# A change to a kernel

A Trainium2 kernel in raw Bass. Each change is traced through the code before it is run; then its result is given, and at the end why.

## The inputs

From the reference program:

~~~python
kernel_name = 'mk_adaln_attn_ffn_d1_seqx_r4_2db937'
~~~

The reference program's inputs, by name, type and shape:

~~~text
x: float32 [32, 64, 1024]
cond_128: float32 [32, 128]
fside_S_0: float32 [64]
L0_cond_W0: float32 [128, 128]
L0_cond_b0: float32 [128]
L0_cond_W1: float32 [128, 128]
L0_cond_b1: float32 [128]
L0_cond_W2: float32 [128, 8]
L0_cond_b2: float32 [8]
L0_cond_weight: float32 [8, 64, 64, 1]
L0_cond_bias_k: float32 [8, 64]
L0_attn_w_attn: float32 [3072, 1024]
L0_attn_w_proj: float32 [1024, 1024]
L0_attn_adapter_wte: float32 [10, 1024]
L0_attn_gating: float32 [1]
L0_cond2_weight: float32 [64, 16, 9]
L0_cond2_c_weight: float32 [64, 128]
L0_ffn_W_base: float32 [1024, 1024]
L0_ffn_b_base: float32 [1024]
L0_ffn_W_router: float32 [8, 1024]
L0_ffn_A: float32 [8, 16, 1024]
L0_ffn_B: float32 [8, 1024, 16]
~~~

## The kernel

This version passes the check below. Parts that the changes do not touch are left out, as marked.

~~~python
from contextlib import ExitStack
import numpy as np
import concourse.bass as bass
from concourse import mybir
F32 = mybir.dt.float32
F32R = mybir.dt.float32r
U32 = mybir.dt.uint32
ALU = mybir.AluOpType
ACT = mybir.ActivationFunctionType
AX = mybir.AxisListType.X
ds = bass.ds
P = 128
NB, NC, L = 32, 64, 1024
TOK = NB * NC
HD = 32
GH = P // HD
NG = L // P
UT = 512
NU = TOK // UT
UB = UT // NC
UP = UB // 2
KC = L // P
NP = NB // 2
NA = 10
# ... lines 25 to 27 left out
TAPS, CG = 9, 16
KW = 2 * NC + 2 * NA
PH = 8
CONV = NC // CG
NF = L + NE * RANK + NE
HALF, KH = L // 2, KC // 2
NJ = NP // 2
NPROD = 7
A11, S1, A22, S2, A12, S4, S3, A21 = range(8)
# ... lines 37 to 39 left out
HIDDEN = NE * RANK + NE
# ... lines 41 to 48 left out
def wait(eng, sem, value):
    if not isinstance(value, int) or value > 0:
        eng.wait_ge(sem, value)
def split_passes(hi_l, lo_l, hi_r, lo_r):
    return ((hi_l, hi_r), (hi_l, lo_r), (lo_l, hi_r))
# ... lines 54 to 63 left out
def mixing(nc, ctx, d, psum, z, z_f, z_raw, ctx_dram, aggb_dram, first_weights, places):
    wst, whi, wlo, whi_f, w_first, w_hi, w_lo = first_weights
    tiny_at, small_at, aggT_at, x_at, aggb_at = places
    bank = [psum[:, 512 * i:512 * (i + 1)] for i in range(8)]
    small_bank, turned_bank, agg_psum = bank[7], bank[3], bank[5:7]
    def sem(name):
        return ctx.enter_context(nc.semaphore(name))
# ... lines 71 to 92 left out
    NX = len(x_at)
# ... lines 94 to 117 left out
    x_in = [sem(f"m_x_in{j}") for j in range(NX)]
# ... lines 119 to 133 left out
    class Sync:
        def load_x(sp, i):
            if i >= NX:
                sp.wait_ge(z_mm, i - NX + 1)
            sp.dma_start(xbuf[i % NX][:], d["x"][2 * i:2 * i + 2].rearrange("b c l -> (b c) l")).then_inc(x_in[i % NX], 16)
        def load_w(sp, x):
            sp.dma_start(wst[:, :, x, :], d["wqkvT"][0][:, :, x, :]).then_inc(w_first[x], 16)
        def begin(sp):
# ... lines 142 to 145 left out
            sp.dma_start(ident[:], d["ident"][0:NB, 0:NB]).then_inc(consts, 16)
# ... lines 147 to 157 left out
            for u in range(1, NU):
                sp.dma_start(aggb[u][:], aggb_dram[:, u * UT:(u + 1) * UT].broadcast_to([P, UT])).then_inc(aggb_in[u], 16)
            Sync.load_w(sp, Q_)
    class Tensor:
        def begin(pe):
            pe.wait_ge(mlp_in, 16)
            pe.matmul(small_bank[:, 0:NB], w0, condT, start=True, stop=True).then_inc(mlp_mm, 1)
            pe.matmul(turned_bank[0:NB, 2 * NB:2 * NB + NC], condT, cwT, start=True, stop=True).then_inc(ctx_mm, 1)
            pe.wait_ge(mlp_act, 1)
            pe.matmul(small_bank[:, 64:64 + NB], w1, h0[:], start=True, stop=True).then_inc(mlp_mm, 1)
# ... lines 168 to 171 left out
            pe.matmul(small_bank[0:NB, 128:128 + NM], ones[0:1, 0:NB], b2[:], start=False, stop=True).then_inc(mlp_mm, 1)
# ... lines 173 to 176 left out
            pe.matmul(small_bank[0:NB, 256:256 + NC], attT[:], biask[:], start=True, stop=True).then_inc(aggb_mm, 1)
            pe.wait_ge(att_spread, 1)
            for n in range(OB):
                for b in range(2):
                    mm = pe.matmul(agg_psum[n // 2][NC * b:NC * (b + 1), 256 * (n % 2):256 * (n % 2 + 1)],
                                   mixw[:, n * NC:(n + 1) * NC], att_sel[:, b, :, :].rearrange("p o i -> p (o i)"),
                                   start=True, stop=True)
                if n % 2:
                    mm.then_inc(agg_mm, 1)
# ... lines 186 to 189 left out
        def mix(pe, i):
            for q in range(2):
                pe.wait_ge(agg_copied[q], 2 if i < UP else 4)
            pe.wait_ge(x_in[i % NX], 16 * (i // NX + 1))
            wait(pe, z_sum, i - 1)
            for c in range(KC):
                mm = pe.matmul(slot_bank(i, c // 4)[:, (c % 4) * P:(c % 4 + 1) * P], xbuf[i % NX][:, c * P:(c + 1) * P],
                               aggT[:, i, :, :].rearrange("p b o -> p (b o)"), start=True, stop=True)
            mm.then_inc(z_mm, 1)
    class Scalar:
        def begin(act):
            for n, (h, b) in enumerate(((h0, b0), (h1, b1))):
                act.wait_ge(mlp_mm, n + 1)
                act.activation(h[:], small_bank[:, 64 * n:64 * n + NB], ACT.Gelu, bias=b[:, 0:1]).then_inc(mlp_act, 1)
# ... lines 204 to 206 left out
            act.activation(attT[:], turned_bank[0:NM, 0:NB], ACT.Copy).then_inc(attT_copied, 1)
            act.wait_ge(aggb_mm, 1)
            act.wait_ge(aggb_spread, 1)
            act.activation(aggb_rows[:], small_bank[0:NB, 256:256 + NC], ACT.Copy).then_inc(aggb_copied, 1)
# ... lines 211 to 222 left out
        def high(act, i):
            act.wait_ge(z_sum, i + 1)
            act.activation(z_place(z, i, 0), raw_place(i), ACT.Copy).then_inc(z_hi, 1)
    class Vector:
        def begin(dve):
# ... lines 228 to 230 left out
            dve.tensor_tensor(ctx_bias[:], turned_bank[0:NB, 2 * NB:2 * NB + NC], fside[:], ALU.add).then_inc(ctx_set, 1)
            dve.wait_ge(mlp_mm, 3)
            dve.reduce_max(stat[:, 0:1], small_bank[0:NB, 128:128 + NM], AX).then_inc(soft, 1)
            dve.wait_ge(soft, 1)
            dve.tensor_scalar(att[:], small_bank[0:NB, 128:128 + NM], stat[:, 0:1], None, ALU.subtract).then_inc(soft, 1)
# ... lines 236 to 263 left out
        def add(dve, i):
# ... lines 265 to 267 left out
            if i % 2 == 0:
                dve.tensor_tensor(raw_place(i), psum[:, 0:1024].rearrange("p (c t) -> p c t", t=P),
                                  bias.broadcast_to([P, KC, P]), ALU.add).then_inc(z_sum, 1)
            else:
                for half in range(2):
                    add = dve.tensor_tensor(raw_place(i)[:, 4 * half:4 * half + 4, :],
                                            slot_bank(i, half).rearrange("p (c t) -> p c t", t=P),
                                            bias.broadcast_to([P, 4, P]), ALU.add)
                add.then_inc(z_sum, 1)
        def low(dve, i):
            dve.wait_ge(z_hi, i + 1)
            dve.tensor_tensor(z_place(z, i, 1), raw_place(i), z_place(z_f, i, 0), ALU.subtract).then_inc(z_lo, 1)
# ... lines 280 to 282 left out
def program(nc, d, psum, z, zbase, y_dram, x1_dram, w_forms, ctx_dram, aggb_dram, weights, out):
    wst, whi, wlo, whi_f, w_first, w_in, w_hi, w_lo = weights
    bank = [psum[:, 512 * i:512 * (i + 1)] for i in range(8)]
    with ExitStack() as ctx:
        def sem(name):
            return ctx.enter_context(nc.semaphore(name))
# ... lines 289 to 295 left out
        wform = [at(f"wform{i}", place, [P, 2, KH, HALF], F32R)
                 for i, place in enumerate([zbase + FORM * i for i in (0, 1, 2, 3, 6, 7)] + [wide_at])]
        PART = KH * P * 4
        act_hi = [at(f"act_hi{f}", acts_at + 2 * PART * f, [P, KH, P], F32R) for f in range(8)]
        act_lo = [at(f"act_lo{f}", acts_at + 2 * PART * f + PART, [P, KH, P], F32R) for f in range(8)]
# ... lines 301 to 304 left out
        w12 = at("w12", spare_at + PART, [P, HALF])
        u2 = at("u2", spare_at + 2 * PART, [P, 2, HALF])
# ... lines 307 to 315 left out
        both = Space(nc, "", adapters.at)
        ident = both.take("ident", [P, P])
        bbase = both.take("bbase", [P, L])
        toep = both.take("toep", [P, CONV, 2, P])
        iota = both.take("iota", [P, NE])
        x8 = both.take("x8", [P, 2 * CONV, L // PH + 1])
# ... lines 322 to 353 left out
        x1 = sb("x1", [P, 2, L])
        xn = sb("xn", [P, 2, L])
        loraB = sb("loraB", [P, 3, HALF])
        loraBlo = at("loraBlo", loraB.manual_sbuf_range[0], [P, 3, HALF], F32R)
        loraBhi = sb("loraBhi", [P, 3, HALF], F32R)
        wh = sb("wh", [P, KC, 2, HIDDEN])
        wh_both = at("wh_both", wh.manual_sbuf_range[0], [P, KC, 2, HIDDEN], F32R)
        x8 = [x8, sb("x8_next", [P, 2 * CONV, L // PH + 1])]
# ... lines 362 to 368 left out
        hwThi = at("hwThi", staged_at + 4 * PART + 2 * P * 4, [P, 2, P], F32R)
        hwTlo = at("hwTlo", staged_at + 4 * PART + 4 * P * 4, [P, 2, P], F32R)
        assert attn.at <= nc.sbuf_usable_end and pairs.at <= nc.sbuf_usable_end
        bS, bY, bQ, bK, bV = bank[0:4], bank[4], bank[5], bank[6], bank[7]
        bAT, bPT, bAD = bS[0], bS[1:3], bS[3]
        SW = 2 * P
        score_slots = psum[:, 0:2 * UP * SW].rearrange("p (j c) -> p j c", c=SW)
        AKT, AVS = 2 * P, 3 * P
# ... lines 377 to 383 stand in the diff
        cleared = sem("a_cleared")
        wte_hi = sem("a_wte_hi")
        wte_lo = sem("a_wte_lo")
# ... lines 387 to 423 left out
        y_copied = sem("a_y_copied")
# ... lines 425 to 434 left out
        wform_in = [sem(f"f_wform_in{i}") for i in range(NPROD)]
# ... lines 436 to 444 left out
        x_in = [sem(f"f_x_in{t}") for t in range(2)]
        act_summed = sem("f_act_summed")
        act_hi_set = sem("f_act_hi")
        act_set = sem("f_act_set")
        prod = sem("f_prod")
# ... lines 450 to 452 left out
        u21_set = sem("f_u21")
        w12_set = sem("f_w12")
        row1_set = sem("f_row1")
        row2_set = sem("f_row2")
        xn_set = sem("f_xn_set")
        x1_out = [sem(f"f_x1_out{t}") for t in range(2)]
        x8_in = [sem(f"f_x8_in{t}") for t in range(2)]
        conv_mm = sem("f_conv_mm")
        conv_set = sem("f_conv_set")
# ... lines 462 to 471 left out
        stored = [sem(f"f_stored{t}") for t in range(2)]
        def place(t):
            return t.manual_sbuf_range[0]
        parts, ctx_out, z_mm, z_sum, z_lo = mixing(
# ... lines 476 to 480 left out
        mix_sync, mix_clear, mix_tensor, mix_scalar, mix_vector = parts
# ... lines 482 to 484 left out
        def last(g):
            return isinstance(g, int) and g == NG - 1
        def refill(g, u):
            return u == NU - 1 and not last(g)
        def y_bank(m):
            return bY if m < NG * NU - 1 else bS[3]
        def prep_at(n):
            g, u = n // NU, n % NU
            if n == NG * NU - 2:
                return NPREP - 1
# ... lines 495 to 500 stand in the diff
        def ffn(G):
            return G >= NJ
# ... lines 503 to 509 stand in the diff
            return (A11, A22, S1, A12, S2, S4, S3) if G else (A11, S1, A22, A12, S2, S4, S3)
        def form_count(order, f, G):
            return sum(len(order(i)) for i in range(G)) + order(G).index(f) + 1
# ... lines 513 to 515 left out
        def _(sp):
            mix_sync.begin(sp)
            mix_sync.load_x(sp, 4)
            for dst, src in ((wte, "wteT"), (cosT, "cos"), (sinT, "sin"), (mask, "mask"), (ident, "ident"),
                             (gate, "gate"), (asel, "asel"), (amask, "amask"), (afold, "afold"), (alow, "alow")):
                sp.dma_start(dst[:], d[src]).then_inc(consts, 16)
            mix_sync.load_w(sp, V_)
            for i in range(5, NP):
                mix_sync.load_x(sp, i)
            sp.wait_ge(z_mm, NP)
            for dst, src in ((iota, "iota"), (bbase, "bbase"), (toep, "toep")):
                sp.dma_start(dst[:], d[src]).then_inc(fconsts, 16)
            def store_y(g, u):
                sp.wait_ge(y_copied, NU * g + u + 1)
                sp.dma_start(y_dram[u * UP:(u + 1) * UP, :, ds(g, 1), :].rearrange("i p a t -> p i (a t)"),
                             ysb[:].rearrange("p (i t) -> p i t", i=UP)).then_inc(y_out, 16)
            def load_prep(k, first_use):
# ... lines 533 to 536 left out
                for r, (s0, s1, ds_) in enumerate(((B11, T1, 3), (B21, B22, 1))):
                    rows = (d["wprojT"][c + KH * r] if gemm == 0 else d["wffnT"][c + KH * r])[:, 0:L]
                    sp.dma_start(prep_raw[:, s0:s1 + 1:ds_, :],
                                 rows.rearrange("p (s n) -> p s n", s=2)[:, :, PREP * h:PREP * (h + 1)]).then_inc(prep_in, 16)
            def store_prep(k):
                gemm, c, h = prep_part(k)
                sp.wait_ge(prep_lo_set, 3 * (k + 1))
                for done, part, s0, s1, src in ((prep_lo_out, 1, 0, 7, prep_lo), (prep_hi_out, 0, 0, 5, prep_hi),
                                                (prep_hi_out, 0, 5, 7, prep_hi_two)):
                    sp.dma_start(w_forms[gemm, s0:s1, :, part, c, PREP * h:PREP * (h + 1)].rearrange("s p n -> p s n"),
                                 src[:].bitcast(F32)).then_inc(done, 16)
                sp.wait_ge(prep_lo_out, 16 * (k + 1))
            def load_form(i):
# ... lines 550 to 562 stand in the diff
                    wait(sp, row1_set, 2 * G - 1 if G else 0)
                else:
                    wait(sp, v2_set, G)
                sp.dma_start(xt[t][:], d["x"][2 * p:2 * p + 2].rearrange("b c l -> (b c) l")).then_inc(x_in[t], 16)
            def load_ctx(p):
                wait(sp, conv_set, 2 * (p - 1) if p >= 2 else 0)
                sp.dma_start(ctxb[p % 2][:], ctx_dram[:, p * P:(p + 1) * P].broadcast_to([P, P])).then_inc(ctxb_in[p % 2], 16)
            def early(u):
                if u == 1:
                    sp.wait_ge(mm_done[V_], NU * (NG - 1) + 1)
                    load_form(0)
                    load_form(1)
                if u == 2:
                    sp.wait_ge(mm_done[V_], NU * (NG - 1) + 2)
                    load_form(2)
                    load_form(3)
                if u == NU - 1:
                    sp.wait_ge(mm_done[V_], NU * NG - 1)
# ... lines 581 to 584 left out
            def unit_step(g, u):
# ... lines 586 to 592 left out
                if n == NG * NU - 1:
                    sp.wait_ge(mm_done[V_], NU * NG)
                    for i in range(4, NPROD):
                        load_form(i)
                if not first(g, u):
                    store_y(*((g, u - 1) if u else (g - 1, NU - 1)))
                if u == 2 and not last(g):
                    for x in (Q_, K_, V_):
                        sp.wait_ge(w_lo[x], g + 1)
                    sp.wait_ge(prep_hi_out, 32 * (prep_at(n - 1) + 1))
                    sp.dma_start(wst[:], d["wqkvT"][ds(g + 1, 1)].rearrange("a p k x c -> p (a k) x c")
                                 ).then_inc(w_in, 16)
            def row_ready(G, t):
                if t == 0:
                    sp.wait_ge(row1_set, 2 * G + 2)
                else:
                    sp.wait_ge(row2_set, G + 1)
            def put_aside(G, t):
# ... lines 611 to 617 stand in the diff
                    q, u = (f - TAPS // 2) % PH, int(f < TAPS // 2)
                    sp.dma_start(x8[p % 2][CG * f:CG * (f + 1), :, u:u + L // PH],
                                 x1_dram[p].rearrange("(g c) (q m) -> c g q m", c=CG, q=PH)[:, :, q, :]
                                 ).then_inc(x8_in[p % 2], 16)
            def store_out(G, t):
                row_ready(G, t)
                p = 2 * (G - NJ) + t
# ... lines 625 to 631 stand in the diff
                    put_aside(G - 1, 1)
# ... lines 633 to 654 stand in the diff
                    store_out(G - 1, 1)
                    load_x(G, 1)
                if G < 2 * NJ - 2:
                    spread(2 * (G - NJ + 2))
                    spread(2 * (G - NJ + 2) + 1)
                store_out(G, 0)
            for G in range(NJ - 1):
                proj_group(G)
# ... lines 663 to 672 stand in the diff
            pool.memset(wte2[:].bitcast(F32), 0.0).then_inc(cleared, 1)
            pool.memset(kbd[:], 0.0).then_inc(cleared, 1)
            pool.wait_ge(z_sum, 2 * UP)
            pool.memset(aprob[:].bitcast(F32), 0.0).then_inc(cleared, 1)
# ... lines 677 to 686 stand in the diff
                                   bbase[:].rearrange("p (m q) -> p q m", q=PH), ALU.add).then_inc(xn_set, 1)
            pool.wait_ge(fconsts, 16 * NFCONST)
            for G in range(NJ, 2 * NJ):
# ... lines 690 to 692 left out
        def _(pe):
            mix_tensor.begin(pe)
            def attend_scores(m, groups):
# ... lines 696 to 702 left out
                for s in range(UP):
                    for b in range(2):
                        for t in range(2):
                            heads = slice(2 * HD * t, 2 * HD * (t + 1))
                            at = (s % 2) * SW
                            mm = pe.matmul(bS[2 * t + s // 2][NC * b:NC * b + NC, at:at + KW],
                                           qr[heads, (2 * s + b) * NC:(2 * s + b + 1) * NC],
                                           kbd[heads, 2 * s + b, :], start=True, stop=True)
                            if s == UP - 1 and b == 1:
                                mm.then_inc(scores, 1)
# ... lines 713 to 725 left out
            def attend_values(m, groups):
# ... lines 727 to 729 left out
                wait(pe, y_copied, m)
# ... lines 731 to 733 left out
                for s in range(UP):
                    for b in range(2):
                        for hp in range(2):
                            mm = pe.matmul(y[2 * HD * hp:2 * HD * (hp + 1), (2 * s + b) * NC:(2 * s + b + 1) * NC],
                                           vbd[:, s, b, hp, :], pT[hp][:, s, NC * b:NC * b + NC],
                                           start=False, stop=True, skip_group_check=True)
                mm.then_inc(y_mm, 1)
# ... lines 741 to 744 left out
            def project_chunk(x, dst, g, u, c):
# ... lines 746 to 749 left out
                for i, (w, zs) in enumerate(split_passes(whi, wlo, z[:, u, 0, c, :], z[:, u, 1, c, :])):
                    mm = pe.matmul(dst, w[:, c, x, :], zs,
                                   start=(c == 0 and i == 0), stop=(c == KC - 1 and i == 2))
                if c == KC - 1:
                    mm.then_inc(mm_done[x], 1)
# ... lines 755 to 762 left out
            def project_adapter(g, n):
# ... lines 764 to 766 left out
                for c in range(KC):
                    for i, w in enumerate((whi, wlo)):
                        mm = pe.matmul(bAD[:, 0:2 * P], wte2[:, c * 2 * NA:c * 2 * NA + P],
                                       w[:, c, K_:V_ + 1, :].rearrange("p x c -> p (x c)"),
                                       start=(c == 0 and i == 0), stop=(c == KC - 1 and i == 1))
                mm.then_inc(akv_mm, 1)
# ... lines 773 to 793 left out
            def product(G, i):
                if G % NJ == 0:
                    pe.wait_ge(wform_in[i], 16 * (G // NJ + 1))
                pe.wait_ge(act_set, form_count(low_order, i, G))
                if i == 0:
                    wait(pe, row1_set, 2 * G - 1 if G else 0)
                if i == 1:
                    wait(pe, row1_set, 2 * G)
                if i == 2:
                    wait(pe, u21_set, G)
                if i == 3:
                    wait(pe, row2_set, G)
                if i == 4:
                    pe.wait_ge(s1_set, G + 1)
                if i == 5:
# ... lines 809 to 838 stand in the diff
                    for half, f in enumerate(halves):
                        pe.wait_ge(act_set, form_count(low_order, f, G))
                        for c in range(KH):
                            w = wh_both[:, KH * half + c, :, :]
                            pe.matmul(bHT[:, t, 0:2 * HIDDEN], act_hi[f][:, c, :], w.rearrange("p s n -> p (s n)"),
                                      start=(half == 0 and c == 0), stop=False, skip_group_check=True)
                            mm = pe.matmul(bHT[:, t, 0:HIDDEN], act_lo[f][:, c, :], w[:, 0, :],
                                           start=False, stop=(half == 1 and c == KH - 1), skip_group_check=True)
                mm.then_inc(hidden_mm, 1)
            def turn_hidden(G):
                j = G - NJ
                pe.wait_ge(hw_set, j + 1)
                for t in range(2):
# ... lines 852 to 859 stand in the diff
                for i in range(AHEAD):
                    mix_tensor.mix(pe, i)
                pe.wait_ge(z_lo, UP)
                i = AHEAD
                for x, dst in ((K_, bK), (Q_, bQ), (V_, bV)):
                    for c in range(KC):
                        project_chunk(x, dst, 0, 0, c)
# ... lines 867 to 872 left out
            for n in range(1, NG * NU):
                unit_step(n // NU, n % NU)
            m = NG * NU - 1
            pe.wait_ge(turned[Q_], NG * NU)
            pe.wait_ge(turned[K_], NG * NU)
            attend_scores(m, NG)
# ... lines 879 to 881 left out
            pe.wait_ge(y_copied, NG * NU - 1)
            product(0, 2)
            pe.wait_ge(vbd_set, NG * NU)
# ... lines 885 to 887 left out
            pe.wait_ge(ashifted, NG * NU)
            attend_values(m, NG)
            product(0, 5)
            product(0, 6)
# ... lines 892 to 905 stand in the diff
                    if G == NJ:
                        pe.wait_ge(lora_lo, 1)
                    pe.wait_ge(hwT_set, G - NJ + 1)
# ... lines 909 to 911 left out
                    pe.wait_ge(w12_set, G + 1)
                    low_rank(G, bB, 1, 1)
# ... lines 914 to 917 left out
        def _(act):
# ... lines 919 to 949 left out
            def y_copy(m):
                act.wait_ge(y_mm, m + 1)
                wait(act, y_out, 16 * m)
                act.activation(ysb[:], y_bank(m)[:], ACT.Copy).then_inc(y_copied, 1)
# ... lines 954 to 960 left out
            def high(G, f):
                if f == A21:
                    act.wait_ge(v2_set, NJ)
                    wait(act, hidden_mm, G - NJ)
                elif G:
                    act.wait_ge(prod, NPROD * (G - 1) + f + 1)
                if f in (S1, S2, S4, S3):
                    act.wait_ge(act_summed, 4 * G + 1 + (S1, S2, S4, S3).index(f))
                    src = act_sum[f][:]
                else:
                    if ffn(G):
                        act.wait_ge(conv_set, 4 * (G - NJ) + (2 if f in (A11, A12) else 4))
                    else:
                        act.wait_ge(y_in, 16 * (G + 1))
                    src = plain(f)
                act.activation(act_hi[f][:], src, ACT.Copy).then_inc(act_hi_set, 1)
            def first_share(G):
                act.wait_ge(prod, NPROD * G + 1)
# ... lines 979 to 989 left out
            def load_form(i):
                act.wait_ge(prod, NPROD * (NJ - 1) + i + 1)
                act.dma_start(wform[i][:].bitcast(F32), w_forms[1, WEIGHT_SLOT[i]]).then_inc(wform_in[i], 16)
            def unit_step(g, u):
# ... lines 994 to 1018 left out
                if u == 0:
                    act.wait_ge(ak_tr, g + 1)
                    wait(act, scores, 2 * n)
                    for h in range(GH):
                        at = 2 * NC + h % 2 * NA
                        cp = act.activation(kbd[HD * h:HD * (h + 1), :, at:at + NA],
                                            bAD[HD * h:HD * (h + 1), AKT:AKT + NA].rearrange("p (b a) -> p b a", b=1)
                                            .broadcast_to([HD, UB, NA]), ACT.Copy)
                    cp.then_inc(akbd_set, 1)
                if n == 0:
                    mix_scalar.high(act, NP - 1)
# ... lines 1030 to 1042 stand in the diff
                wait(act, y_mm, n)
                if n == 0:
                    act.wait_ge(cleared, NCLEAR)
                for b in range(2):
# ... lines 1047 to 1049 left out
                            bV[NC * b:NC * (b + 1), :].rearrange("p (s a h e) -> p s a h e", s=UP, a=2, h=2)[:, :, :, h, :],
                            ACT.Copy)
                cp.then_inc(vbd_set, 1)
            for n in range(NG * NU):
# ... lines 1054 to 1059 stand in the diff
            next_forms(1)
            def group(G):
                j = G - NJ
                high(G, S3)
# ... lines 1064 to 1070 left out
                if ffn(G):
                    act.wait_ge(hw_tr, j + 1)
                    wait(act, lora_mm, 4 * j)
                    act.activation(hwThi[:], bHT[:, :, HT:512], ACT.Copy).then_inc(hwT_hi, 1)
# ... lines 1075 to 1079 left out
                if G == 2:
# ... lines 1081 to 1083 left out
                    act.activation(loraBhi[:], loraB[:], ACT.Copy).then_inc(lora_hi, 1)
# ... lines 1085 to 1087 left out
        def _(dve):
# ... lines 1089 to 1109 left out
            def rotate(x, src, dst, n, used, count):
# ... lines 1111 to 1123 left out
                dve.tensor_tensor(dst[:], dst[:], rot[:], ALU.add).then_inc(rotated[x], 1)
            def attend_softmax(m):
                maskb = mask[:].rearrange("p (a b k) -> p a b k", a=1, b=1).broadcast_to([P, UP, 2, NC])
                def spread(t, k):
                    return stat[:, t, k, :].rearrange("p (a b) -> p a b", b=1).broadcast_to([P, 8, NC])
                def aspread(k):
                    return astat[:, k, :].rearrange("p (a b) -> p a b", b=1).broadcast_to([P, UP * GH, NA])
                for t in range(2):
                    dve.wait_ge(scores, 2 * m + t + 1)
                    wait(dve, p_tr, 2 * m)
                    dve.tensor_tensor(prob[t][:].rearrange("p (s h) k -> p s h k", h=2),
                                      score_slots[:, UP * t:UP * (t + 1), 0:2 * NC].rearrange("p s (h k) -> p s h k", k=NC),
                                      maskb, ALU.add).then_inc(masked, 1)
# ... lines 1137 to 1139 left out
                    dve.tensor_tensor(prob[t][:], prob[t][:], spread(t, 0), ALU.subtract).then_inc(shifted, 1)
# ... lines 1141 to 1146 left out
                for t in range(2):
                    dve.wait_ge(exped, 2 * m + t + 1)
                    dve.tensor_reduce(stat[:, t, 1, :], prob[t][:], AX, ALU.add).then_inc(row_sum, 1)
# ... lines 1150 to 1152 left out
                    dve.tensor_tensor(prob[t][:], prob[t][:], spread(t, 2), ALU.mult).then_inc(probs, 1)
                dve.wait_ge(aexped, m + 1)
                dve.tensor_reduce(astat[:, 1, :], atmp[:], AX, ALU.add).then_inc(asum, 1)
# ... lines 1156 to 1163 left out
                parts = aprob[:, :, 0:3 * AR].rearrange("p i (c t k) -> p c t i k", c=3, t=2)
                flat = atmp[:].rearrange("p (t i h) a -> p t i (h a)", t=2, i=UP)
                dve.tensor_copy(parts[:, 0], flat).then_inc(aprob_hi, 1)
                dve.wait_ge(aprob_hi, m + 1)
                dve.tensor_tensor(parts[:, 1], flat, parts[:, 0].bitcast(F32), ALU.subtract).then_inc(aprobs, 1)
                dve.tensor_copy(parts[:, 2], parts[:, 0].bitcast(F32)).then_inc(aprobs, 1)
            def prep_sums(k):
                dve.wait_ge(prep_in, 32 * (k + 1))
                part = prep_raw
                def take(dst, a, b, done):
                    wait(dve, prep_sum, done)
                    dve.tensor_tensor(part[:, dst, :], part[:, a, :], part[:, b, :], ALU.subtract).then_inc(prep_sum, 1)
                take(T3, B22, T1, 0)
                take(T1, T1, B11, 0)
                take(T2, B22, T1, 4 * k + 2)
                take(T4, B21, T2, 4 * k + 3)
# ... lines 1180 to 1186 left out
            def add_up(G, f):
                if G:
                    dve.wait_ge(prod, NPROD * (G - 1) + f + 1)
                if ffn(G):
                    dve.wait_ge(conv_set, 4 * (G - NJ) + 4)
                else:
                    dve.wait_ge(y_in, 16 * (G + 1))
                if f == S1:
                    ins = dve.tensor_tensor(act_sum[S1][:], plain(A21), plain(A22), ALU.add)
                elif f == S2:
                    dve.wait_ge(act_summed, 4 * G + 1)
                    ins = dve.tensor_tensor(act_sum[S2][:], act_sum[S1][:], plain(A11), ALU.subtract)
                elif f == S4:
                    dve.wait_ge(act_summed, 4 * G + 2)
                    ins = dve.tensor_tensor(act_sum[S4][:], plain(A12), act_sum[S2][:], ALU.subtract)
                else:
                    ins = dve.tensor_tensor(act_sum[S3][:], plain(A11), plain(A21), ALU.subtract)
                ins.then_inc(act_summed, 1)
            def low(G, f):
                dve.wait_ge(act_hi_set, form_count(form_order, f, G))
                src = act_sum[f][:] if f in (S1, S2, S4, S3) else plain(f)
                dve.tensor_tensor(act_lo[f][:], src, act_hi[f][:].bitcast(F32), ALU.subtract).then_inc(act_set, 1)
            def shares(G):
                dve.wait_ge(s1_set, G + 1)
                if ffn(G):
                    dve.wait_ge(xn_set, 2 * (G - NJ) + 1)
                else:
                    dve.wait_ge(x_in[0], 16 * (G + 1))
                dve.tensor_tensor(w12[:], s1[:], x_of(G, 0)[:, HALF:L], ALU.add)
                if ffn(G):
                    dve.wait_ge(xn_set, 2 * (G - NJ) + 2)
                else:
                    dve.wait_ge(x_in[1], 16 * (G + 1))
                dve.tensor_tensor(u2[:], x_of(G, 1).rearrange("p (s n) -> p s n", s=2),
                                  s1[:].rearrange("p (s n) -> p s n", s=1).broadcast_to([P, 2, HALF]), ALU.add
                                  ).then_inc(v2_set, 1)
                dve.wait_ge(v2_set, G + 1)
                dve.wait_ge(prod, NPROD * G + 2)
                dve.tensor_tensor(u2[:, 1, :], bC[:], u2[:, 1, :], ALU.add).then_inc(u22_set, 1)
            def share21(G):
                if ffn(G):
                    dve.wait_ge(lora_mm, 4 * (G - NJ) + 3)
                else:
                    dve.wait_ge(prod, NPROD * G + 3)
                dve.wait_ge(v2_set, G + 1)
                dve.tensor_tensor(u2[:, 0, :], bD[:], u2[:, 0, :], ALU.add).then_inc(u21_set, 1)
# ... lines 1233 to 1244 stand in the diff
                                         other.rearrange("p (m q) -> p m q", q=PH), ALU.add)
            def out11(G):
                if ffn(G):
                    dve.wait_ge(lora_mm, 4 * (G - NJ) + 1)
                else:
                    dve.wait_ge(prod, NPROD * G + 5)
                out_half(G, 0, 0, bA, x_of(G, 0)[:, 0:HALF]).then_inc(row1_set, 1)
            def out12(G):
                if ffn(G):
                    dve.wait_ge(lora_mm, 4 * (G - NJ) + 2)
                else:
                    dve.wait_ge(prod, NPROD * G + 6)
                dve.wait_ge(w12_set, G + 1)
                out_half(G, 0, 1, bC, w12[:]).then_inc(row1_set, 1)
            def row2(G):
                dve.wait_ge(prod, NPROD * G + 7)
                dve.wait_ge(u21_set, G + 1)
                out_half(G, 1, 0, bB, u2[:, 0, :])
                out_half(G, 1, 1, bB, u2[:, 1, :]).then_inc(row2_set, 1)
            def convolved(p):
                t = p % 2
                dve.wait_ge(ctxb_in[t], 16 * (p // 2 + 1))
                for b in range(2):
# ... lines 1268 to 1274 stand in the diff
                base = ROUTE_ALL * (G - NJ)
                count = [0]
                def done(ins):
# ... lines 1278 to 1283 left out
                dve.tensor_tensor(hid[:], bHT[:, :, 0:HIDDEN], hid[:], ALU.add).then_inc(hid_set, 1)
# ... lines 1285 to 1305 left out
                for t in range(2):
                    ins = dve.tensor_tensor(hw[:, t, :].rearrange("p (e r) -> p e r", r=RANK),
                                            hid[:, t, 0:P].rearrange("p (e r) -> p e r", r=RANK),
                                            we[:, t, 2, :].rearrange("p (e a) -> p e a", a=1).broadcast_to([P, NE, RANK]),
                                            ALU.mult)
                ins.then_inc(hw_set, 1)
            def split_hidden(G):
                dve.wait_ge(hwT_hi, G - NJ + 1)
                wait(dve, lora_mm, 4 * (G - NJ))
                dve.tensor_tensor(hwTlo[:], bHT[:, :, HT:512], hwThi[:].bitcast(F32), ALU.subtract).then_inc(hwT_set, 1)
            def first_forms():
                add_up(0, S1)
# ... lines 1318 to 1329 stand in the diff
                    mix_on(UP + 1, UP + 2)
                    mix_vector.weight_lo(dve, Q_)
                    mix_on(UP + 2, UP + 4)
                    mix_vector.weight_lo(dve, V_)
                    mix_on(UP + 4, NP - 5)
                if n == 1:
# ... lines 1336 to 1346 stand in the diff
                if n == 1:
                    mix_vector.low(dve, NP - 1)
                    dve.memset(x8[0][0:P // 2, :, 0:1], 0.0).then_inc(edges, 1)
                    dve.memset(x8[0][P // 2:P, :, L // PH:L // PH + 1], 0.0).then_inc(edges, 1)
# ... lines 1351 to 1363 left out
                if prep_at(n) is not None:
                    prep_low(prep_at(n))
                if n == NG * NU - 1:
                    first_forms()
            for n in range(NG * NU):
                unit_step(n // NU, n % NU)
            attend_softmax(NG * NU - 1)
            def group(G):
                if G:
                    row2(G - 1)
                    add_up(G, S3)
                    low(G, S3)
                if ffn(G):
                    router(G)
# ... lines 1378 to 1384 stand in the diff
                    add_up(G + 1, S1)
                    add_up(G + 1, S2)
                    low(G + 1, S1)
                    out11(G)
                    low(G + 1, A12)
                    out12(G)
                    add_up(G + 1, S4)
                    low(G + 1, S2)
                    low(G + 1, S4)
                elif G < 2 * NJ - 1:
                    share12(G)
# ... lines 1396 to 1402 left out
                    low(G + 1, A21)
                    add_up(G + 1, S1)
                    add_up(G + 1, S2)
                    low(G + 1, S1)
                    out11(G)
                    out12(G)
                    if ffn(G):
                        share21(G)
                    add_up(G + 1, S4)
                    low(G + 1, S2)
                    low(G + 1, S4)
                else:
                    share12(G)
                    split_hidden(G)
# ... lines 1417 to 1423 stand in the diff
                    dve.memset(x8[1][P // 2:P, :, L // PH:L // PH + 1], 0.0).then_inc(edges, 1)
                if G == 2:
                    dve.wait_ge(lora_in, 16)
                    dve.tensor_tensor(loraB[:, 2, :], loraB[:, 0, :], loraB[:, 1, :], ALU.subtract).then_inc(lora_diff, 1)
                if G == 3:
# ... lines 1429 to 1432 left out
                    dve.tensor_tensor(loraBlo[:], loraB[:], loraBhi[:].bitcast(F32), ALU.subtract).then_inc(lora_lo, 1)
# ... lines 1434 to 1436 left out
def build(nc, d, out):
# ... lines 1438 to 1442 left out
    with ExitStack() as ctx:
        psum = ctx.enter_context(nc.psum_tensor("psum", [P, 8 * 512], F32))
# ... lines 1445 to 1455 left out
def constants():
# ... lines 1457 to 1461 left out
    row, part = np.arange(P) % (GH * NA), np.arange(P) // (GH * NA)
# ... lines 1463 to 1473 left out
def layouts(v):
    w = v["L0_cond2_weight"]
    toep = np.zeros((P, CONV, 2, P), np.float32)
# ... lines 1477 to 1516 left out
~~~

## The check

Each version is built for the chip and then run in the instruction-level simulator with its race detector on. The run must end, and the outputs must be finite and agree with the reference within bounds. A version can fail by a data race, a semaphore race, a deadlock, NaN or inf, wrong values, a read of memory that it has not written, or a refusal by the build. The simulator fills memory that was never written with NaN and refuses most reads of bytes that still belong to an earlier tile. The race detector takes semaphore waits and drains, with what follows from them, as order. Queue order serves between TensorE's matmuls and transposes, except in the row-tile case below; on another engine it does not order a compute instruction's write after an earlier compute instruction's read, whatever the distance. It also counts as data races, when nothing orders them, two engines on one PSUM bank and 32-partition quadrant, reads included; two matmuls from different row tiles of one tiling mode into one bank and quadrant; and two Pool instructions in which different Q7 cores both read or both write the same 16 partitions, the cores being counted from each operand's start partition. A wait on an engine's compute instruction covers its earlier compute instructions. Most reads of SBUF or PSUM bytes last written under another tensor's name are refused, padding included.

## Change 1, to the kernel above

~~~diff
--- before.py
+++ after.py
@@ -377,7 +377,6 @@
         AR = GH * NA
         bA, bC, bD, bB = bank[6], bank[5], bank[4], bank[7]
         prod_bank = (bA, bC, bD, bB, bA, bC, bB)
-        bConv = psum[:, 0:2 * 512]
         bHT = psum[:, 2 * 512:4 * 512].rearrange("p (t n) -> p t n", t=2)
         HT = 512 - P
         consts = sem("a_consts")
@@ -495,6 +494,8 @@
             return 2 * g + u - 1 if n > 0 and u < 2 else None
         def prep_part(k):
             return k // 8, k % 8 // 2, k % 2
+        def conv_banks(p):
+            return psum[:, 2 * 512:4 * 512] if p == 1 else psum[:, 0:2 * 512]
         def plain(f):
             t, half = {A11: (0, 0), A12: (0, 1), A21: (1, 0), A22: (1, 1)}[f]
             return raw[:, t, KH * half:KH * (half + 1), :]
@@ -503,7 +504,7 @@
         def form_order(G):
             if ffn(G):
                 return A11, A12, A22, A21, S1, S2, S4, S3
-            return (A11, A22, S1, S2, A12, S4, S3) if G else (A11, A22, A12, S1, S2, S4, S3)
+            return (A11, A22, S1, S2, A12, S4, S3) if G else (A11, S1, A22, A12, S2, S4, S3)
         def low_order(G):
             if ffn(G):
                 return form_order(G)
@@ -550,13 +551,14 @@
                 sp.dma_start(wform[i][:].bitcast(F32), w_forms[0, WEIGHT_SLOT[i]]).then_inc(wform_in[i], 16)
             def load_y(G):
                 wait(sp, act_summed, 4 * G)
+                if G == 1:
+                    sp.wait_ge(act_set, 4)
                 sp.wait_ge(y_out, 16 * (NU * (NG - 1) + G // 2 + 1))
                 sp.dma_start(raw[:], y_dram[2 * G:2 * G + 2].rearrange("i p k t -> p i k t")).then_inc(y_in, 16)
             def load_x(G, t):
                 p = 2 * (G % NJ) + t
                 if ffn(G):
-                    sp.wait_ge(x1_out[t], 16 * NJ)
-                    wait(sp, stored[t], 16 * (G - NJ))
+                    sp.wait_ge(stored[t], 16 * (G - NJ))
                     sp.dma_start(x1[:, t, :], x1_dram[p]).then_inc(x_in[t], 16)
                     return
                 if t == 0:
@@ -611,7 +613,8 @@
                 row_ready(G, t)
                 sp.dma_start(x1_dram[2 * G + t], x1[:, t, :]).then_inc(x1_out[t], 16)
             def spread(p):
-                load_ctx(p)
+                if p not in (2, 3):
+                    load_ctx(p)
                 sp.wait_ge(x1_out[p % 2], 16 * (p // 2 + 1))
                 wait(sp, conv_mm, 2 * (p - 1) if p >= 2 else 0)
                 for f in range(PH):
@@ -625,7 +628,6 @@
                 sp.dma_start(out[2 * p:2 * p + 2].rearrange("b c l -> (b c) l"), x1[:, t, :]).then_inc(stored[t], 16)
             for n in range(NG * NU):
                 unit_step(n // NU, n % NU)
-            store_y(NG - 1, NU - 1)
             def proj_group(G):
                 if G >= 1:
                     put_aside(G - 1, 0)
@@ -633,22 +635,23 @@
                 load_y(G + 1)
                 load_x(G + 1, 1)
                 if G == 0:
+                    store_y(NG - 1, NU - 1)
                     sp.wait_ge(y_out, 16 * NG * NU)
                     sp.dma_start(loraB[:, 0:2, :], d["loraB"].rearrange("p (s n) -> p s n", s=2)).then_inc(lora_in, 16)
                     sp.dma_start(wh[:, :, 1, :], d["wffnT"][:, :, L:NF].rearrange("q p n -> p q n")).then_inc(wh_in, 16)
                 if G in (1, 2):
                     spread(G - 1)
                 load_x(G + 1, 0)
+                if G in (NJ - 3, NJ - 2):
+                    spread(G - NJ + 5)
             def turn_group():
                 G = NJ - 1
                 put_aside(G - 1, 0)
                 put_aside(G - 1, 1)
-                spread(2)
-                spread(3)
+                load_ctx(2)
+                load_ctx(3)
                 put_aside(G, 0)
-                load_x(G + 1, 0)
                 put_aside(G, 1)
-                load_x(G + 1, 1)
             def ffn_group(G):
                 if G > NJ:
                     load_x(G, 0)
@@ -663,10 +666,14 @@
             turn_group()
             for G in range(NJ, 2 * NJ):
                 ffn_group(G)
-            store_out(2 * NJ - 1, 1)
+            for part in range(2):
+                cols = slice(HALF // 2 * part, HALF // 2 * (part + 1))
+                sp.wait_ge(row2_set, 2 * NJ + part)
+                sp.dma_start(out[NB - 2:NB].rearrange("b c (s n) -> (b c) s n", s=2)[:, :, cols],
+                             x1[:, 1, :].rearrange("p (s n) -> p s n", s=2)[:, :, cols]).then_inc(stored[1], 16)
             sp.wait_ge(y_out, 16 * NG * NU)
-            for t in range(2):
-                sp.wait_ge(stored[t], 16 * NJ)
+            sp.wait_ge(stored[0], 16 * NJ)
+            sp.wait_ge(stored[1], 16 * (NJ + 1))
         @block.gpsimd
         def _(pool):
             mix_clear(pool)
@@ -677,10 +684,15 @@
             pool.wait_ge(z_mm, NP)
             pool.memset(vbd[:], 0.0).then_inc(cleared, 1)
             def add_bias(G, t):
-                pool.wait_ge(x_in[t], 16 * (G + 1))
-                if G > NJ and t == 0:
+                if G == NJ and t == 0:
+                    pool.wait_ge(row1_set, 2)
+                elif G == NJ:
+                    pool.wait_ge(row2_set, 1)
+                elif t == 0:
+                    pool.wait_ge(x_in[0], 16 * G)
                     pool.wait_ge(row1_set, 2 * G - 1)
-                if G > NJ and t == 1:
+                else:
+                    pool.wait_ge(x_in[1], 16 * G)
                     pool.wait_ge(v2_set, G)
                 pool.tensor_tensor(xn[:, t, :].rearrange("p (m q) -> p q m", q=PH),
                                    x1[:, t, :].rearrange("p (q m) -> p q m", q=PH),
@@ -809,30 +821,36 @@
                     pe.wait_ge(u22_set, G + 1)
                 if i == 6:
                     pe.wait_ge(w12_set, G + 1)
-                for c in range(KH):
-                    for n, (a, w) in enumerate(split_passes(act_hi[i], act_lo[i], 0, 1)):
-                        mm = pe.matmul(prod_bank[i][:], a[:, c, :], wform[i][:, w, c, :],
-                                       start=(i < 4 and c == 0 and n == 0), stop=(c == KH - 1 and n == 2),
-                                       skip_group_check=True)
-                mm.then_inc(prod, 1)
+                parts = 2 if G == 2 * NJ - 1 and prod_bank[i] is bB else 1
+                for part in range(parts):
+                    cols = slice(HALF // parts * part, HALF // parts * (part + 1))
+                    for c in range(KH):
+                        for n, (a, w) in enumerate(split_passes(act_hi[i], act_lo[i], 0, 1)):
+                            mm = pe.matmul((prod_bank[i], bank[0])[part][:, cols], a[:, c, :], wform[i][:, w, c, cols],
+                                           start=(i < 4 and c == 0 and n == 0), stop=(c == KH - 1 and n == 2),
+                                           skip_group_check=True)
+                    if part == parts - 1 or i == NPROD - 1:
+                        mm.then_inc(prod, 1)
             def convolve(p):
+                if p == 1:
+                    pe.wait_ge(y_copied, NG * NU)
                 if p == 0:
                     pe.wait_ge(fconsts, 16 * NFCONST)
                     pe.wait_ge(edges, 4)
                 pe.wait_ge(x8_in[p % 2], 16 * PH * (p // 2 + 1))
-                wait(pe, conv_set, 2 * p)
+                wait(pe, conv_set, 2 * p if p >= 2 else 0)
                 for b in range(2):
                     for g in range(CONV):
                         for j in range(2):
                             o = 512 * b + P * g
-                            mm = pe.matmul(bConv[:, o:o + P], x8[p % 2][:, CONV * b + g, j:j + P], toep[:, g, j, :],
+                            mm = pe.matmul(conv_banks(p)[:, o:o + P], x8[p % 2][:, CONV * b + g, j:j + P], toep[:, g, j, :],
                                            start=(j == 0), stop=(j == 1))
                     mm.then_inc(conv_mm, 1)
             def hidden(G):
                 j = G - NJ
                 if j == 0:
                     pe.wait_ge(wh_lo, 1)
-                    pe.wait_ge(y_copied, NG * NU)
+                    pe.wait_ge(conv_set, 4)
                 wait(pe, hid_set, j)
                 wait(pe, hwT_set, j)
                 for t, halves in enumerate(((A11, A12), (A21, A22))):
@@ -852,8 +870,11 @@
                     tr = pe.transpose(bHT[:, t, HT:512], hw[:, t, :], ident[:])
                 tr.then_inc(hw_tr, 1)
             def low_rank(G, dst, t, part):
-                for h, w in split_passes(hwThi, hwTlo, loraBhi, loraBlo):
-                    mm = pe.matmul(dst[:], h[:, t, :], w[:, part, :], start=False, stop=True, skip_group_check=True)
+                dsts = (dst[:, 0:HALF // 2], bank[0][:, HALF // 2:HALF]) if G == 2 * NJ - 1 and dst is bB else (dst[:],)
+                for n, to in enumerate(dsts):
+                    cols = slice(HALF // len(dsts) * n, HALF // len(dsts) * (n + 1))
+                    for h, w in split_passes(hwThi, hwTlo, loraBhi, loraBlo):
+                        mm = pe.matmul(to, h[:, t, :], w[:, part, cols], start=False, stop=True, skip_group_check=True)
                 mm.then_inc(lora_mm, 1)
             def first_step():
                 AHEAD = UP + 2
@@ -892,14 +913,16 @@
             def group(G):
                 if ffn(G):
                     hidden(G)
+                if G in (NJ - 3, NJ - 2):
+                    convolve(G - NJ + 3)
                 for i in range(4):
                     product(G, i)
                 if ffn(G):
                     turn_hidden(G)
-                if NJ - 1 <= G < 2 * NJ - 1:
+                if NJ <= G < 2 * NJ - 1:
                     convolve(2 * (G - NJ + 1))
                 product(G, 4)
-                if NJ - 1 <= G < 2 * NJ - 1:
+                if NJ <= G < 2 * NJ - 1:
                     convolve(2 * (G - NJ + 1) + 1)
                 product(G, 5)
                 if ffn(G):
@@ -1030,13 +1053,15 @@
                 if prep_at(n) is not None:
                     prep_high(prep_at(n))
                 if n == NG * NU - 1:
-                    for f in form_order(0):
+                    for f in form_order(0)[:4]:
                         high(0, f)
                 act.wait_ge(mm_done[V_], n + 1)
                 wait(act, v_tr, n)
                 act.activation(vT[:], bV[:], ACT.Copy).then_inc(vT_copied, 1)
                 if refill(g, u):
                     split_hi(V_, g + 1, n + 1)
+                if n == NG * NU - 1:
+                    high(0, S2)
                 if att:
                     y_copy(n - 1)
                 act.wait_ge(v_tr, n + 1)
@@ -1054,6 +1079,8 @@
                 unit_step(n // NU, n % NU)
             m = NG * NU - 1
             attend_exp(m)
+            high(0, S4)
+            high(0, S3)
             first_share(0)
             attend_copies(m)
             y_copy(m)
@@ -1233,12 +1260,21 @@
             def share12(G):
                 dve.wait_ge(prod, NPROD * G + 4)
                 dve.wait_ge(v2_set, G + 1)
+                if G == 2 * NJ - 1:
+                    h = HALF // 2
+                    dve.tensor_tensor(w12[:, 0:h], bB[:, 0:h], w12[:, 0:h], ALU.add)
+                    dve.tensor_tensor(w12[:, h:HALF], bank[0][:, h:HALF], w12[:, h:HALF], ALU.add).then_inc(w12_set, 1)
+                    return
                 dve.tensor_tensor(w12[:], bB[:], w12[:], ALU.add).then_inc(w12_set, 1)
             def out_half(G, t, half, src, other):
                 if ffn(G):
                     dve.wait_ge(xn_set, 2 * (G - NJ) + t + 1)
+                    if G == NJ:
+                        dve.wait_ge(x1_out[t], 16 * NJ)
                     return dve.tensor_tensor(x1[:, t, HALF * half:HALF * (half + 1)], src[:], other, ALU.add)
                 wait(dve, x1_out[t], 16 * G)
+                if G == 1:
+                    dve.wait_ge(xn_set, t + 1)
                 span = slice(P // 2 * half, P // 2 * (half + 1))
                 return dve.tensor_tensor(x1[:, t, :].rearrange("p (q m) -> p m q", q=PH)[:, span, :],
                                          src.rearrange("p (m q) -> p m q", q=PH),
@@ -1268,7 +1304,7 @@
                     dve.wait_ge(conv_mm, 2 * p + b + 1)
                     dve.tensor_tensor(
                         raw[:, t, :, NC * b:NC * (b + 1)].rearrange("p q (g o) -> p g q o", g=CONV),
-                        bConv[:, 512 * b:512 * (b + 1)].rearrange("p (g q o) -> p g q o", g=CONV, q=PH),
+                        conv_banks(p)[:, 512 * b:512 * (b + 1)].rearrange("p (g q o) -> p g q o", g=CONV, q=PH),
                         ctxb[t][:, b * NC:(b + 1) * NC].rearrange("p (g a o) -> p g a o", g=CONV, a=1)
                         .broadcast_to([P, CONV, PH, CG]), ALU.add).then_inc(conv_set, 1)
             def router(G):
@@ -1318,12 +1354,8 @@
                 add_up(0, S2)
                 add_up(0, S4)
                 add_up(0, S3)
-                for f in (A11, S1, A22, A12):
+                for f in (A11, S1, A22, A12, S2):
                     low(0, f)
-                dve.wait_ge(act_summed, 4)
-                for f in (S2, S4):
-                    low(0, f)
-                low(0, S3)
             def unit_step(g, u):
                 n = NU * g + u
                 if n == 0:
@@ -1336,11 +1368,11 @@
                     dve.wait_ge(cleared, NCLEAR - 1)
                 if not first(g, u):
                     attend_softmax(n - 1)
-                if prep_at(n) is not None:
-                    prep_sums(prep_at(n))
                 rotate(K_, bK, kr, n, ((kbd_set, n),), n)
                 if n == 0:
                     mix_on(NP - 5, NP - 1)
+                if prep_at(n) is not None:
+                    prep_sums(prep_at(n))
                 rotate(Q_, bQ, qr, n, ((scores, 2 * n),), n)
                 if n == 0:
                     mix_on(NP - 1, NP)
@@ -1378,7 +1410,22 @@
                 shares(G)
                 if not ffn(G):
                     share21(G)
-                if G < NJ - 1:
+                if G == 0:
+                    low(0, S4)
+                    low(0, S3)
+                    share12(0)
+                    out11(0)
+                    out12(0)
+                    for f in (A11, A22):
+                        low(1, f)
+                    add_up(1, S1)
+                    add_up(1, S2)
+                    low(1, S1)
+                    low(1, A12)
+                    add_up(1, S4)
+                    low(1, S2)
+                    low(1, S4)
+                elif G < NJ - 1:
                     low(G + 1, A11)
                     low(G + 1, A22)
                     share12(G)
@@ -1417,7 +1464,13 @@
                     out11(G)
                     out12(G)
                     share21(G)
-                    row2(G)
+                    for part in range(2):
+                        cols = slice(HALF // 2 * part, HALF // 2 * (part + 1))
+                        dve.wait_ge(prod, NPROD * G + 7 + part)
+                        dve.wait_ge(u21_set, G + 1)
+                        dve.tensor_tensor(x1[:, 1, :].rearrange("p (s n) -> p s n", s=2)[:, :, cols],
+                                          (bB, bank[0])[part][:, cols].rearrange("p (s n) -> p s n", s=1)
+                                          .broadcast_to([P, 2, HALF // 2]), u2[:, :, cols], ALU.add).then_inc(row2_set, 1)
                 if G == 1:
                     dve.wait_ge(y_copied, NG * NU)
                     dve.memset(x8[1][0:P // 2, :, 0:1], 0.0).then_inc(edges, 1)
~~~

### Trace

1. The hunks in order.
   - `bConv` goes. `conv_banks(p)` gives banks 2-3 for p == 1 and banks 0-1 otherwise.
   - `form_order(0)` becomes A11, S1, A22, A12, S2, S4, S3.
   - `load_y(1)` gains `act_set` 4. The ffn `load_x` loses its `x1_out` wait.
   - `spread(2)` and `spread(3)` move to proj groups 5 and 6. Their `load_ctx` stays in `turn_group`.
   - `store_y(7, 3)` moves into `proj_group(0)`. `load_x(8, t)` goes.
   - The last store is cut in two column halves (`row2_set` 16, 17; `stored[1]` 144).
   - `add_bias(8, t)` now reads the `x1` of group 0.
   - Group 15 splits its bB products between bank 7 and bank 0. `low_rank`, `share12` and the last row follow.
   - `convolve(0)` and `convolve(1)` move to PE groups 5 and 6. `hidden(8)` waits on `conv_set` 4.
   - ACT highs and DVE lows of group 0 are spread out. `prep_sums` moves between the rotations. `out_half` gains waits at G == 8 and G == 1.

2. Constants: NP=16, NJ=NG=8, NU=4, NPROD=7, HALF=512. Form indices are A11 0, S1 1, A22 2, S2 3, A12 4, S4 5, S3 6, A21 7.

3. Can the early convolutions hang? `spread(0)` and `spread(1)` run in proj groups 1 and 2. The edges reach 4 in DVE group 1. PE group 5 runs `convolve(0)`, which waits `x8_in[0]` 128. SP in proj group 5 issues `load_y(6)` and both `load_x(6, ·)`, then `spread(2)` waits `conv_mm` 2, met at the start of PE group 5. Group 6 is the same with `conv_mm` 4. Neither needs a later SP line. This closes.

4. Are the banks free? Banks 0 and 1 held scores and transposes. By PE group 5, PE has waited on `act_set` of group 4, and DVE raises that after its last softmax. The ACT copies out of the transpose banks come before `attend_values`. Banks 2 and 3 include the last y bank, and `if p == 1: pe.wait_ge(y_copied, NG * NU)` covers it. Products use banks 4-7, so both results survive until DVE group 7. `convolve(2)` waits `conv_set` 4, and so does `hidden(8)`.

5. Does `convolved(0)` writing `raw` still follow the reads of group 7? `conv_mm` now comes two groups early and proves nothing about group 7, and DVE queue order does not cover a write after a read. `share12(7)` waits `prod` 53, that is `product(7, 3)`, which waited on `act_set` for S2. The DVE issue order is A11, A22, S1, A12, S2, so all plain lows are covered. The S3 add is covered by `act_summed`, then ACT, then `act_hi_set` in `low(7, S3)`. The `convolved` call itself is in left-out lines; the printed `share12(G)` heads that branch.

6. ctxb: `load_ctx(2)` waits `conv_set` 2 and `load_ctx(3)` waits 4, both met in DVE group 7. Does DVE need `put_aside(7, 0)` first? `out11(7)` needs `x1_out[0]` 112, from `put_aside(6, 0)`, issued earlier. No cycle. `spread(4)` then waits `conv_mm` 6, as before.

7. x1 and xn. Group 8 needs pairs 0 and 1. Pool waits `row1_set` 2 and `row2_set` 1, so it reads the `x1` rows that group 0 wrote in the same (q m) layout. Group 1 overwrites them only after `dve.wait_ge(xn_set, t + 1)`. Group 8 writes `x1` after `x1_out[t]` 128, covering the store of group 7. Group 9 waits `x_in` 144: eight projection loads plus the first ffn load give 9. This closes.

8. Could `xn` share bytes with something live during groups 0 to 7? At `row1_set` 2, `product(0, 5)` is done, so `attend_values(31)` is done too. `y_copy(31)`, its store and the `xt` loads can still run later. The addresses of `ysb` and `xt` are left out, so no finding follows. This stays as a risk.

9. The dropped `x1_out` wait: `load_x(9, t)` waits `stored[t]` 16. That store followed a DVE write which waited `x1_out[t]` 128. The read of `x1_dram[2 + t]` is therefore ordered.

10. `load_y(1)`: the moved `store_y` had supplied order through `y_copied` 32. The new `act_set` 4 covers lows A11, S1, A22, A12, and through `act_hi_set` the ACT reads; `act_summed` 4 covers the adds. S2, S4 and S3 read `act_sum`, not `raw`. `y_out` 464 covers unit 0. `load_x(1, 1)` waits `v2_set` 1, which needs `prod` 1 and `x_in`, not the last y store. `y_copy(31)` needs `y_out` 496, issued in `unit_step(31)`. No cycle.

11. Group 0 forms. DVE lows are A11, S1, A22, A12, S2, then after `share21(0)` S4, S3, matching `act_hi_set` 1 to 7. `low(0, S2)` needs the ACT high after the vT copy, which waits only on V work. `shares(0)` needs `prod` 2 and `share21` needs `prod` 3, neither needing S4. `product(0, 5)` needs `act_set` 6 and `u22_set` 1, both raised before `out12(0)` waits `prod` 6. `product(0, 6)` needs `w12_set` 1, also raised earlier.
   - The removed `dve.wait_ge(act_summed, 4)`: ACT waits 2, 3, 4 for S2, S4, S3 and the low waits on that high, so each `act_sum` read is ordered.
   - `add_up(1, f)` waits `prod` f + 1, so the old sums are consumed.

12. Group 15 counts. Products 0-2 give 3 and product 3 raises once after both parts (4). Products 4 and 5 give 6, and product 6 raises twice (7, 8). DVE waits 105 + 7 and 105 + 8. Part 1 writes `bank[0][:, 256:512]` with start at i == 3. The Trainium skill's PSUM page says start clears the bits of the whole bank, and nothing else lives there then. `low_rank` and product 6 add without start after `w12_set`. Bank 0's last reader, `convolved(14)`, precedes the group 15 lows that PE waits on. DVE reads bank 7 while PE fills bank 0: different banks, so no collision.

13. Last row: out, broadcast PSUM and `u2` are all [128, 2, 256], with one PSUM input, legal on VectorE. Pool's read of `x1[:, 1]` is covered by `xn_set` 16 in `shares(15)`. `row2_set` is 15 before, then 16 and 17. `stored[1]` is 7 stores plus 2 = 9, times 16 = 144, and for the last two stores, in flight together, only the full total is waited on.

14. `prep_sums` after the K rotation waits only on `prep_in` and its own sums. The printed ACT `prep_high` comes after, and rotate K needs nothing from it.

15. No fault follows from the printed lines. The riskiest new access is Pool writing `xn` from group 0's `x1`, closed against overwriting by `dve.wait_ge(xn_set, t + 1)`; only the unseen placement of `xn` stays open. A pass is the forecast.

Verdict before the run: it passes the check (chance of passing: 80 in 100).

### Result

The version passed the check. It also gave the right result on a Trainium2 chip.

## Why change 1 passed

A near version failed with a data race:

~~~text
PsumBankConflict: PSUM bank conflict (core 0): PE WRITE(psum) and the earlier DVE READ(psum) both use PSUM bank 2, partitions 0-31, and nothing orders them: the earlier instruction is DVE instruction #1310 and engine PE is only synchronized with DVE instructions through #1308.
Prior Instruction I-12924 : DVE TensorTensor wait:S[f_conv_mm]>=3 out=[dt.float32@f_raw_80_set+1024:[[2048, 128], [16, 4], [128, 8], [1, 16]]] in=[dt.float32@psum_set+1024:[[4096, 128], [1, 512]], dt.float32@f_ctxb1_135_set:[[128, 128], [16, 4], [0, 8], [1, 16]]] op=AluOpType.add  update:S[f_conv_set]++1
[cut]
~~~

From that version to this one (the hunks that bear on the fault; 4 others are left out):

~~~diff
--- before.py
+++ after.py
@@ -850,5 +851,5 @@
                 if j == 0:
                     pe.wait_ge(wh_lo, 1)
-                    pe.wait_ge(y_copied, NG * NU)
+                    pe.wait_ge(conv_set, 4)
                 wait(pe, hid_set, j)
                 wait(pe, hwT_set, j)
~~~

The easiest place to break was the handover of banks 2 and 3. `conv_banks(1)` puts the second convolution there, and `bHT` uses the same two banks. DVE reads them in `convolved(1)`, and PE then writes them in `hidden(8)`, so PE must wait for that read. Here `pe.wait_ge(conv_set, 4)` does it: `convolved` raises `conv_set` twice per pair, so 4 covers both halves of pairs 0 and 1.

The near version had `pe.wait_ge(y_copied, NG * NU)` in that place, which orders only the old y copy. Its message shows a DVE read at `psum_set+1024` (bank 2) after `f_conv_mm` >= 3, raising `f_conv_set`: the first half of `convolved(1)`. PE was synchronized through DVE #1308 and the read is #1310. The PE instruction is not named; likely it is the first matmul of `hidden(8)` into `bHT[:, 0, ...]`. The rule comes from the message and the check: two engines on one bank and 32-partition quadrant need an order. The PSUM page of the Trainium skill says the chip raises an error rather than arbitrating. The four other hunks are not printed; they are marked as not bearing on the fault.

The trace in hindsight. The forecast was right. Step 4 decided it: it names the wait of `hidden(8)` on `conv_set` 4 beside the reuse of banks 2-3, though step 15 ranks the `xn` write as riskiest instead. Step 12 is false in "Bank 0's last reader, `convolved(14)`": PE group 14 also runs `convolve(15)`, and `conv_banks(15)` is banks 0-1, so the last reader is `convolved(15)`. Its order still holds, since `high` for A22 of group 15 waits `conv_set` 32. Step 5 rested on the left-out call of `convolved`; step 8 left the placement of `xn` open. The pass settles both for the simulator, and the chip's result was also right.

To carry over. When a PSUM result is moved into banks that another matmul group reuses, check that the reusing matmul is ordered after the last read of that result, by a wait on that read's semaphore or on something that follows from it, and not only after the banks' older user.
